# A change to a kernel

A Trainium2 kernel in raw Bass. Each change is traced through the code before it is run; then its result is given, and at the end why.

## The kernel

This version passes the check below. Parts that the changes do not touch are left out, as marked.

~~~python
import math
from contextlib import ExitStack
import numpy as np
import concourse.bass as bass
from concourse import mybir
F32 = mybir.dt.float32
F32R = mybir.dt.float32r
I32 = mybir.dt.int32
BF16 = mybir.dt.bfloat16
ALU = mybir.AluOpType
ACT = mybir.ActivationFunctionType
AXIS = mybir.AxisListType
P = 128
B, S, D, DC = 16, 256, 256, 512
TILES = B * S // P
TS = S // P
DK = D // P
FK = DC // P
GROUP = 512
GT = GROUP // P
HALF = GROUP // 2
NG = B * S // GROUP
HEADS, HD = 8, 32
QH = 4
F = 1024
RANK = 64
CYCLES = 3
LANES = 6
PAIRS = NG * CYCLES // 2
PAIR_ROUND = PAIRS // 2
AHEAD = 2
SMALL = 4
CTXS = 4
PAIRS_A = B // 2
POOL_XS = 4
UNITS = ((2, 3, 4, 5), (6, 7, 8), (9, 10), (11, 12), (13, 14), (15,))
LO = 16
HI = S // LO
QT = S + P
LAG0 = 512
FAR = 1 << 26
LN_EPS = 1e-5
RMS_EPS = 1e-5
LOGP = -0.001
DT = -math.log(-math.expm1(LOGP))
SCALE = 1.0 / math.sqrt(HD)
PARTS = 4
Q_LO, Q_HI, K_HI, K_LO = range(PARTS)
GCOL = 8
MASK_ROW = 3 * HD
STACK_DMAS = 3 * QH + 1
SHIFTS = 2
LEAD = 2
HEAD = 6
KB = 1024
MASKED = -1e30
OUT_BANK = (7, 5)
def group_of(p, u):
    return NG // 2 * (p // PAIR_ROUND) + 2 * (p % 2) + u
def enters(p):
    return 0 <= p < PAIRS and p % PAIR_ROUND < 2
def leaves(p):
    return 0 <= p < PAIRS and p % PAIR_ROUND >= PAIR_ROUND - 2
def entered_before(p):
    return sum(1 for q in range(p) if enters(q))
def left_by(p):
    return 2 * sum(1 for q in range(p + 1) if leaves(q))
def last_item(n):
    p = PAIR_ROUND * (n // (NG // 2)) + PAIR_ROUND - 2 + n % (NG // 2) // 2
    return 2 * p + n % 2
def units_at(p):
    return UNITS[p] if p < len(UNITS) else ()
def turn_bank(b):
    return 6 if b >= AHEAD or b % 2 == 0 else 4
def mix_bank(b):
# ... lines 76 to 81 stand in the diff
    eng.wait_ge(sem, count)
def need_alone(eng, sem, count, passed):
    if isinstance(count, int):
        return need(eng, sem, count)
    eng.wait_ge(sem, count)
    eng.sem_inc(passed, 1)
def over_pairs(eng, n, body):
    body(0, 0)
    body(1, 1)
    with eng.Fori(1, n // 2 - 1) as i:
        body(2 * i, 0)
        body(2 * i + 1, 1)
    body(n - 2, 0)
    body(n - 1, 1)
def over_batches(eng, body):
    for b in range(HEAD):
        body(b, b % 2)
    with eng.Fori(HEAD // 2, B // 2 - 1) as i:
        body(2 * i, 0)
        body(2 * i + 1, 1)
    for b in range(B - 2, B):
        body(b, b % 2)
def enters_late(b):
    return NG // 2 + b - 1 if isinstance(b, int) and 1 <= b <= NG // 2 else None
def beyond(b, n):
    return isinstance(b, int) and b >= n
def is_last(b, n):
    return isinstance(b, int) and b == n - 1
def is_at(b, n):
    return isinstance(b, int) and b == n
def is_first(b):
    return isinstance(b, int) and b == 0
def build(nc, x, ctx_in, lens, mask, g_xattn, g_ffn, w_in, b_in, g_res, g_init,
          cn_w1, cn_b1, cn_w2, cn_b2, cn_w3, cn_b3, cn_w4, cn_b4,
          gc_w1, gc_b1, gc_w2, gc_b2, gc_w3, gc_b3, adaptive_range,
          w_src, b_src, w_tgt, b_tgt, w_out, b_out, u1, v1, b1, u2, v2, b2, out):
    x_dram = x.rearrange("b (k p) d -> b p k d", p=P)
    ctx_dram = ctx_in.rearrange("b (k p) d -> b p k d", p=P)
    out_dram = out.rearrange("(n c) (k p) d -> n p c k d", c=GROUP // S, p=P)
    with ExitStack() as whole:
        def sb(name, shape, dt=F32, stack=whole):
            return stack.enter_context(nc.sbuf_tensor(name, shape, dt))
        def sem(name):
            return whole.enter_context(nc.semaphore(name))
        banks = whole.enter_context(nc.psum_tensor("bank", [P, 8, 512], F32))
        bank = [banks[:, i, :] for i in range(8)]
        x_sb = sb("x_sb", [P, TILES, D])
        mu = sb("mu", [P, TILES])
        rstd = sb("rstd", [P, TILES])
        ident = sb("ident", [P, P])
        lag0_dt = sb("lag0_dt", [P, 1])
        neg_half = sb("neg_half", [P, 2 * TS])
        one_rows = sb("one_rows", [1 + SHIFTS, P])
        sgn = sb("sgn", [P, 1])
        gates = sb("gates", [P, 4])
        mask_b = sb("mask_b", [P, B, S])
        mask_col = sb("mask_col", [P, B, TS])
        gres_col = sb("gres_col", [P, DK])
        bout_b = sb("bout_b", [P, D])
        b2_b = sb("b2_b", [P, D])
        bv_b = sb("bv_b", [P, D])
        arange = sb("arange", [P, 1])
        k_tt = sb("k_tt", [P, 1])
        k_gt = sb("k_gt", [P, 1])
        k_one = sb("k_one", [P, 1])
        wsrcT = sb("wsrcT", [P, FK, 2 * D])
# ... lines 148 to 243 left out
        with ExitStack() as st:
            sb("c_first", [P, 4 * KB + KB // 2], F32, st)
            c_junk = sb("c_junk", [P, TS, QH, S], BF16, st)
            c_nmx = [sb(f"c_nmx{h}", [P, TS, QH], F32, st) for h in range(2)]
            c_sum = [sb(f"c_sum{h}", [P, TS, QH], F32, st) for h in range(2)]
            c_ln = [sb(f"c_ln{h}", [P, TS, QH], F32, st) for h in range(2)]
            c_inv = [sb(f"c_inv{h}", [P, TS, QH], F32, st) for h in range(2)]
            c_fix = [sb(f"c_fix{h}", [P, TS, QH], F32, st) for h in range(2)]
            c_shift = [sb(f"c_shift{h}", [P, TS, SHIFTS, QH], F32R, st) for h in range(2)]
            c_rows = [sb(f"c_rows{h}", [TS * SHIFTS * QH, P], F32R, st) for h in range(2)]
            sb("c_second", [P, 2448 + S], F32, st)
            c_pT = [sb(f"c_pT{h}", [P, QH, TS * S], F32, st) for h in range(2)]
            c_xnT = [sb(f"c_xnT{s}", [P, DK, S], F32, st) for s in range(2)]
            c_upT = [sb(f"c_upT{s}", [P, DK, S], F32, st) for s in range(2)]
            c_stack = [None, sb("c_stack1", [MASK_ROW + 1 + SHIFTS, 2, QH, DK, S], F32R, st)]
            c_stack[0] = sb("c_stack0", [MASK_ROW + 1 + SHIFTS, 2, QH, DK, S], F32R, st)
# ... lines 260 to 268 left out
        with ExitStack() as st:
# ... lines 270 to 276 left out
            d_pT += [sb(f"d_pT{s}", [P, GROUP], F32R, st) for s in range(1, LEAD)]
# ... lines 278 to 316 left out
        c_s_ps, c_mx_ok, c_sum_ok, c_ln_ok, c_inv_ok = (sem("c_" + n) for n in (
            "scores_in_psum", "max_ready", "sums_ready", "log_sums_ready", "inverse_sums_ready"))
        c_fixed, c_shift_hi, c_shift_ok, c_rows_ps, c_rows_ok, c_rows_in = (sem("c_" + n) for n in (
            "shift_chain", "shift_high_ready", "shift_parts_ready", "shift_rows_in_psum", "shift_rows_ready", "shift_rows_in"))
        s_neg, s_onerow, s_ones = sem("mask_rows_ready"), sem("ones_ready"), sem("stack_ones_in")
        c_sT_ps, c_pT_ok, c_up_ps, c_up_ok, c_out_ps, c_xb, c_x3 = (sem("c_" + n) for n in (
# ... lines 323 to 327 left out
        d_xn_ok, d_xT_ps, d_xT_ok, d_p_ps, d_p_ok, d_h_ps, d_h_ok = (sem("d_" + n) for n in (
# ... lines 329 to 383 left out
        def _(sp):
# ... lines 385 to 418 left out
            def stack_c(b, s, thirds):
# ... lines 420 to 424 left out
                if b < 2 and 0 in thirds:
                    sp.wait_ge(s_onerow, 1)
                    sp.dma_start(c_stack[s][MASK_ROW:MASK_ROW + 1 + SHIFTS, :, :, :, :]
                                 .rearrange("p a j g (k t) -> p (a j g k) t", t=P).bitcast(F32),
                                 one_rows[:].unsqueeze(1).to_broadcast([1 + SHIFTS, 2 * QH * DK * TS, P]))\
                        .then_inc(s_ones, 16)
                for c in thirds:
                    first, step = ((Q_HI, K_HI - Q_HI), (Q_LO, K_HI - Q_LO), (Q_HI, K_LO - Q_HI))[c]
                    for j in range(QH):
# ... lines 434 to 437 left out
            def masks_c(b, s):
                if b < 2:
                    sp.wait_ge(s_ones, 16 * (b + 1))
                sp.dma_start(
                    c_stack[s][MASK_ROW:MASK_ROW + 1, 1, :, :, :].rearrange("p j g t -> p (j g) t").bitcast(F32),
                    neg_row[b:b + 1, :].unsqueeze(1).to_broadcast([1, QH * DK, S])).then_inc(c_stack_in, 16)
            def rows_c(b, s, hg):
                sp.wait_ge(c_rows_ok, 2 * b + hg + 1)
                for tc in range(TS):
                    sp.dma_start(
                        c_stack[s][MASK_ROW + 1:MASK_ROW + 1 + SHIFTS, 0, :, hg, tc * P:(tc + 1) * P].bitcast(F32),
                        c_rows[hg][tc * SHIFTS * QH:(tc + 1) * SHIFTS * QH, :].bitcast(F32)).then_inc(c_rows_in, 16)
# ... lines 450 to 455 left out
            for b in range(B):
                if b > 0:
                    rows_c(b - 1, 1 - b % 2, 1)
                if b + 1 < B:
                    stack_c(b + 1, 1 - b % 2, (0, 1))
                rows_c(b, b % 2, 0)
# ... lines 462 to 466 left out
            rows_c(B - 1, 1, 1)
# ... lines 468 to 481 left out
        def _(pool):
# ... lines 483 to 591 left out
            def body_c(b, s):
                if not is_last(b, B):
# ... lines 594 to 601 left out
                if is_at(b, HEAD - 1):
# ... lines 603 to 623 left out
        def _(act):
# ... lines 625 to 647 left out
            def turned_a(b):
                act.wait_ge(a_xsT_ps, b + 1)
                need(act, a_out_ps, b - 1)
                nc.scalar.copy(a_xsT[b % 2][:].rearrange("p c t -> p (c t)"), bank[turn_bank(b)][:])\
# ... lines 652 to 691 left out
            def global_b(p, layer):
# ... lines 693 to 699 left out
                elif layer == 1:
# ... lines 701 to 718 left out
            nc.scalar.copy(gres_col[:], bank[7][:, 4:4 + DK]).then_inc(s_gate, 1)
# ... lines 720 to 765 left out
                unit_a(7)
                unit_a(8)
                layer4_b(0, 0)
                layer4_b(0, 1)
                turned_b(3)
                layer2_b(1, 0)
                layer1_b(1, 1, 1)
                layer1_b(1, 1, 0)
                layer2_b(1, 1)
            def slot_b(p):
                units = units_at(p)
                if p < PAIRS:
                    global_b(p - 1, 0)
                    layer1_b(p, 0, 0)
                    layer1_b(p, 0, 1)
                    global_b(p - 1, 1)
                layer3_b(p - 1)
                global_b(p - 1, 2)
                if units:
                    unit_a(units[0])
                if p < PAIRS:
                    layer1_b(p, 1, 1)
                layer4_b(p - 1, 0)
                layer4_b(p - 1, 1)
                if p == PAIRS:
                    return
                layer1_b(p, 1, 0)
                if len(units) > 1:
                    unit_a(units[1])
                if p in (PAIR_ROUND - 1, PAIR_ROUND):
                    turned_b(group_of(p + 1, 0))
                layer2_b(p, 0)
                layer2_b(p, 1)
                if p in (PAIR_ROUND - 1, PAIR_ROUND):
                    turned_b(group_of(p + 1, 1))
                weights_turned(p)
            def ctxT_c(b, s, h, src=4):
                need(act, c_ctxT_ps, 2 * b + 2 - h)
                need(act, c_v_ps, b - 1)
                nc.scalar.copy(c_ctxT[s][:, 2 * h:2 * h + 2, :].rearrange("p c t -> p (c t)"),
                               bank[src + h][:]).then_inc(c_ctxT_ok, 1)
            def xnTq_c(b, src=5):
                need(act, c_xnT_ps, b + 1)
                need(act, c_q_ps, b)
                need(act, c_xnT_ok, b)
                nc.scalar.copy(c_xnTq[:].rearrange("p c t -> p (c t)"), bank[src][:]).then_inc(c_xnTq_ok, 1)
            def xnT_c(b, s):
                need(act, c_xnTq_ok, b + 1)
                need(act, c_out_ps, b - 1)
                nc.scalar.copy(c_xnT[s][:], c_xnTq[:]).then_inc(c_xnT_ok, 1)
            def sums_c(b, hg, tc):
                n = 2 * b + hg
                need(act, c_mx_ok, TS * n + tc + 1)
                need(act, c_shift_ok, n - 1)
                for j in range(QH):
                    op = nc.scalar.activation(c_junk[:, tc, j, :], scores(tc)[:, j, :], ACT.Exp,
                                              bias=c_nmx[hg][:, tc, j:j + 1],
                                              accum_out=c_sum[hg][:, tc, j:j + 1])
                op.then_inc(c_sum_ok, 1)
            def logs_c(b, hg):
                n = 2 * b + hg
                need(act, c_sum_ok, TS * (n + 1))
                nc.scalar.activation(c_ln[hg][:], c_sum[hg][:], ACT.Ln).then_inc(c_ln_ok, 1)
                need(act, c_ln_ok, n + 1)
                nc.scalar.activation(c_inv[hg][:], c_ln[hg][:], ACT.Exp, scale=-1.0).then_inc(c_inv_ok, 1)
            def rows_c(b, hg):
# ... lines 832 to 838 stand in the diff
                need(act, c_up_ps, n - 1)
                nc.scalar.activation(c_pT[hg][:, :, q * S:(q + 1) * S], scores(q), ACT.Exp).then_inc(c_pT_ok, 1)
            def update_c(b, s, hg):
                need(act, c_up_ps, 2 * b + hg + 1)
                need(act, c_out_ps, b - 1)
                nc.scalar.copy(c_upT[s][:, hg, :], bank[6][:, hg * S:(hg + 1) * S]).then_inc(c_up_ok, 1)
            def v_c(b, s):
                need(act, c_vraw, b + 1)
                need(act, c_up_ps, 2 * (b - 1))
                for k in range(TS):
                    op = nc.scalar.activation(c_v[s][:, k, :], c_vb[:, k, :], ACT.Copy,
                                              scale=mask_col[:, bass.ds(b, 1), k])
                op.then_inc(c_v_ok, 1)
            def xnT_d(n, c):
                need(act, d_xT_ps, 2 * n + 2 - c)
                need(act, d_p_ps, n - 1)
                nc.scalar.copy(d_xnT[n % 2][:, c, :], bank[4 + c][:]).then_inc(d_xT_ok, 1)
            def last_c(b, s):
                rows_c(b - 1, 1)
# ... lines 858 to 873 stand in the diff
                if last:
                    last_c(b, s)
                    return
                if not first:
                    rows_c(b - 1, 1)
                sums_c(b, 0, 0)
                sums_c(b, 0, 1)
                logs_c(b, 0)
                if not first:
                    probsT_c(b - 1, 1, 0)
                if not first:
                    probsT_c(b - 1, 1, 1)
                if ahead:
                    ctxT_c(b + 2, s, 1)
                if not first:
                    update_c(b - 1, 1 - s, 1)
                v_c(b + 1, 1 - s)
                if ahead:
                    ctxT_c(b + 2, s, 0)
                rows_c(b, 0)
                sums_c(b, 1, 0)
                sums_c(b, 1, 1)
                logs_c(b, 1)
                probsT_c(b, 0, 0)
                probsT_c(b, 0, 1)
                xnT_c(b + 1, 1 - s)
                if ahead:
                    xnTq_c(b + 2)
                update_c(b, s, 0)
            first_slot_b()
            second_slot_b()
            for p in range(2, PAIRS - 1):
                slot_b(p)
            act.wait_ge(s_wc, 16 * len(loads_c))
            ctxT_c(0, 0, 1, 5)
            ctxT_c(0, 0, 0, 7)
            xnTq_c(0, 6)
            slot_b(PAIRS - 1)
            xnT_c(0, 0)
            slot_b(PAIRS)
            ctxT_c(1, 1, 1)
            ctxT_c(1, 1, 0)
            v_c(0, 0)
            xnTq_c(1)
            nc.scalar.preload_act_table_set("natural_log_exp_and_others")
            over_batches(act, body_c)
            probsT_c(B - 1, 1, 0)
            probsT_c(B - 1, 1, 1)
            update_c(B - 1, 1, 1)
            act.wait_ge(s_wd, 16 * len(loads_d))
            def hidden_d(n, j):
                m = 4 * n + j
                need(act, d_h_ps, m + 1)
                need(act, d_q_ps, m - 1)
                for e in range(2):
                    op = nc.scalar.activation(d_h[j % 2][:, e, :], bank[2 * (j % 2) + e][:],
                                              ACT.Gelu_apprx_tanh, bias=b1_col[:, 2 * j + e:2 * j + e + 1])
                op.then_inc(d_h_ok, 1)
            def body_d(n):
                hidden_d(n, 0)
                hidden_d(n, 1)
                if n + LEAD < NG:
                    xnT_d(n + LEAD, 1)
                    xnT_d(n + LEAD, 0)
                hidden_d(n, 2)
                hidden_d(n, 3)
# ... lines 940 to 942 left out
        def _(pe):
# ... lines 944 to 1001 left out
            def layer1_b(p, u, h):
# ... lines 1003 to 1010 left out
                elif u == 1:
# ... lines 1012 to 1037 left out
            def global_b(p, layer):
# ... lines 1039 to 1047 left out
                elif layer == 1:
# ... lines 1049 to 1172 left out
                if units:
                    next_unit()
                if p < PAIRS:
                    layer1_b(p, 1, 1)
                layer4_b(p - 1)
                if p == PAIRS:
                    return
                layer1_b(p, 1, 0)
                if len(units) > 1:
                    next_unit()
                if p in (PAIR_ROUND - 1, PAIR_ROUND):
                    turn_b(group_of(p + 1, 0), p + 1)
                layer2_b(p, 0)
                layer2_b(p, 1)
                if p in (PAIR_ROUND - 1, PAIR_ROUND):
                    turn_b(group_of(p + 1, 1), p + 1)
                turn_weights(p)
            first_slot_b()
            second_slot_b()
            for p in range(2, PAIRS - 1):
                slot_b(p)
            def ctxT_c(b, s, h, dst=4):
                need(pe, c_ctx_in[s], 8 * (b - s) + 16)
                if not (isinstance(b, int) and b < 2):
                    need(pe, (c_vraw, c_q_ok)[h], b)
                for c in range(2):
                    for k in range(TS):
                        f = 2 * h + c
                        op = nc.tensor.transpose(bank[dst + h][:, c * S + k * P:c * S + (k + 1) * P],
                                                 c_ctx[s][:, k, f * P:(f + 1) * P], ident[:])
                op.then_inc(c_ctxT_ps, 1)
            def k_c(b, s, dst=4, parts=range(DK)):
                need(pe, c_ctxT_ok, 2 * b + 2)
                for m in parts:
                    for f in range(FK):
                        op = mm(bank[dst][:, m * S:(m + 1) * S], wsrcT[:, f, m * P:(m + 1) * P],
                                c_ctxT[s][:, f, :], start=f == 0, stop=f == FK - 1)
                if DK - 1 in parts:
                    op.then_inc(c_k_ps, 1)
            def xnT_c(b, s, dst=5):
                need(pe, c_xn_ok, b + 1)
                need(pe, c_ctxT_ok, 2 * b + 1)
                for c in range(DK):
                    for k in range(TS):
                        op = nc.tensor.transpose(bank[dst][:, c * S + k * P:c * S + (k + 1) * P],
                                                 c_xn[s][:, k, c * P:(c + 1) * P], ident[:])
                op.then_inc(c_xnT_ps, 1)
            def v_c(b, s, k):
                if k == 0:
                    need(pe, c_k_ok, b + 1)
                for f in range(FK):
                    op = mm(bank[4][:, k * D:(k + 1) * D], c_ctxT[s][:, f, k * P:(k + 1) * P],
                            wsrcT[:, f, D:2 * D], start=f == 0, stop=f == FK - 1)
                if k == TS - 1:
                    op.then_inc(c_v_ps, 1)
            def q_c(b, s, dst=5):
                need(pe, c_xnTq_ok, b + 1)
                for m in range(DK):
                    for c in range(DK):
                        op = mm(bank[dst][:, m * S:(m + 1) * S], wtgtT[:, c, m * P:(m + 1) * P],
                                c_xnTq[:, c, :], start=c == 0, stop=c == DK - 1)
                op.then_inc(c_q_ps, 1)
            def scores_c(b, s, hg):
                n = 2 * b + hg
                need(pe, c_stack_in, 16 * STACK_DMAS * (b + 1))
# ... lines 1238 to 1244 stand in the diff
                        op = mm(scores(tc)[:, j, :], c_stack[s][0:MASK_ROW + 1, 0, j, hg, tc * P:(tc + 1) * P],
                                c_stack[s][0:MASK_ROW + 1, 1, j, hg, :], start=True, stop=True)
                    op.then_inc(c_s_ps, 1)
            def rows_c(b, hg):
                n = 2 * b + hg
# ... lines 1250 to 1264 stand in the diff
                for j in range(QH):
                    op = mm(scores(q)[:, j, :], c_stack[s][rows, 1, j, hg, q * P:(q + 1) * P],
                            c_stack[s][rows, 0, j, hg, :], start=True, stop=True)
                op.then_inc(c_sT_ps, 1)
            def update_c(b, s, hg):
                if is_first(b) and hg == 0:
                    pe.wait_ge(b_x2, NG)
                need(pe, c_pT_ok, TS * (2 * b + hg + 1))
# ... lines 1273 to 1280 stand in the diff
                        h = QH * hg + j
                        op = mm(bank[6][j * HD:(j + 1) * HD, hg * S:(hg + 1) * S],
                                c_v[s][:, q, h * HD:(h + 1) * HD], c_pT[hg][:, j, q * S:(q + 1) * S],
                                start=q == 0, stop=q == TS - 1)
                op.then_inc(c_up_ps, 1)
            def out_part(s, k, f):
                src = c_xnT[s][:, f, :] if f < DK else c_upT[s][:, f - DK, :]
                return mm(bank[7][:, k * D:(k + 1) * D], src[:, k * P:(k + 1) * P], woutT[:, f, :],
                          start=f == 0, stop=f == 2 * DK - 1)
            def out_begin(b, s, k=0):
                if k == 0:
                    need(pe, c_xnT_ok, b + 1)
                    need(pe, c_x3, b)
                for f in range(DK):
                    out_part(s, k, f)
            def out_c(b, s, begun=(0,)):
                need(pe, c_up_ok, 2 * b + 2)
                for k in range(TS):
                    for f in range(DK if k in begun else 0, 2 * DK):
                        op = out_part(s, k, f)
                op.then_inc(c_out_ps, 1)
            def xnT_d(n, c):
                need(pe, d_xn_ok, n + 1)
                if c == 0:
                    pe.wait_ge(c_vraw, B)
# ... lines 1306 to 1311 stand in the diff
                    op = nc.tensor.transpose(bank[4 + c][:, k * P:(k + 1) * P],
                                             d_xn[n % 2][:, k, c * P:(c + 1) * P], ident[:])
                op.then_inc(d_xT_ps, 1)
            def lowrank_d(n):
                if n == 0:
                    pe.wait_ge(s_wd, 16 * len(loads_d))
                need(pe, d_xT_ok, 2 * n + 2)
                for c in range(DK):
                    for half in range(2):
                        op = mm(bank[4][half * RANK:(half + 1) * RANK, 0:HALF], u1_sb[:, c, :],
                                d_xnT[n % 2][:, c, half * HALF:(half + 1) * HALF], start=c == 0, stop=c == DK - 1)
                op.then_inc(d_p_ps, 1)
            def last_c(b, s):
                scores_c(b, s, 0)
# ... lines 1326 to 1344 stand in the diff
                    last_c(b, s)
                    return
                scores_c(b, s, 0)
                if not first:
                    rows_c(b - 1, 1)
                q_c(b + 1, 1 - s)
                v_c(b + 1, 1 - s, 0)
                if first:
                    back_b(NG - 1)
                if not first:
                    scoresT_c(b - 1, 1 - s, 1, 0)
                if ahead:
                    ctxT_c(b + 2, s, 1)
                if not first:
                    out_begin(b - 1, 1 - s)
                    scoresT_c(b - 1, 1 - s, 1, 1)
                v_c(b + 1, 1 - s, 1)
                if not first:
                    update_c(b - 1, 1 - s, 1)
                scores_c(b, s, 1)
                if ahead:
                    ctxT_c(b + 2, s, 0)
                rows_c(b, 0)
                if not first:
                    out_c(b - 1, 1 - s)
                if ahead:
                    k_c(b + 2, s, 4, range(0, 1))
                if is_at(b, B - 2):
                    xnT_d(0, 1)
                    xnT_d(0, 0)
                scoresT_c(b, s, 0, 0)
                scoresT_c(b, s, 0, 1)
                if ahead:
                    k_c(b + 2, s, 4, range(1, DK))
                    xnT_c(b + 2, s)
                if is_at(b, B - 2):
                    lowrank_d(0)
                update_c(b, s, 0)
            pe.wait_ge(s_wT, WT_BANKS)
            ctxT_c(0, 0, 1, 5)
            ctxT_c(0, 0, 0, 7)
            xnT_c(0, 0, 6)
            slot_b(PAIRS - 1)
            pe.wait_ge(c_ctxT_ok, 2)
            q_c(0, 0, 7)
            k_c(0, 0, 6)
            slot_b(PAIRS)
            for k in range(TS):
                for f in range(FK):
                    op = mm(bank[3][:, k * D:(k + 1) * D], c_ctxT[0][:, f, k * P:(k + 1) * P],
                            wsrcT[:, f, D:2 * D], start=f == 0, stop=f == FK - 1)
            op.then_inc(c_v_ps, 1)
            pe.wait_ge(b_x2, NG - 2)
            ctxT_c(1, 1, 1)
            ctxT_c(1, 1, 0)
            back_b(NG - 2)
            k_c(1, 1)
            xnT_c(1, 1)
# ... lines 1403 to 1410 stand in the diff
                for e in range(2):
                    mm(bank[2 * (j % 2) + e][:], v1_hi[:, 2 * j + e, :], d_pT[n % LEAD][:], start=True, stop=False)
                    op = mm(bank[2 * (j % 2) + e][:], v1_lo[:, 2 * j + e, :], d_pT[n % LEAD][:],
                            start=False, stop=True)
                op.then_inc(d_h_ps, 1)
            def second_d(n, j):
                need(pe, d_h_ok, 4 * n + j + 1)
                need(pe, d_q_ok, n)
                for e in range(2):
                    for half in range(2):
                        op = mm(bank[6][half * RANK:(half + 1) * RANK, 0:HALF], u2_sb[:, 2 * j + e, :],
                                d_h[j % 2][:, e, half * HALF:(half + 1) * HALF],
                                start=j == 0 and e == 0, stop=j == 3 and e == 1)
                op.then_inc(d_q_ps, 1)
            def out_d(n, s):
                if n == 0:
                    pe.wait_ge(c_x3, B)
                need(pe, d_q_ok, n + 1)
                need(pe, d_y_ok, 2 * n)
                for k in range(2):
                    for half in range(2):
                        ranks = slice(half * RANK, (half + 1) * RANK)
                        op = mm(bank[OUT_BANK[half]][:, k * D:(k + 1) * D], d_qT[s][ranks, k * P:(k + 1) * P],
                                v2_sb[ranks, :], start=True, stop=True)
                op.then_inc(d_y_ps, 1)
            def body_d(n):
                if n > 0:
                    hidden_d(n, 0)
                    hidden_d(n, 1)
                if n + LEAD < NG:
                    xnT_d(n + LEAD, 1)
                    xnT_d(n + LEAD, 0)
                second_d(n, 0)
                hidden_d(n, 2)
                second_d(n, 1)
                hidden_d(n, 3)
                if n + LEAD < NG:
                    lowrank_d(n + LEAD)
                if n > 0:
                    out_d(n - 1, 1 - n % 2)
                second_d(n, 2)
                second_d(n, 3)
            pe.wait_ge(s_v1, 2)
            pe.wait_ge(c_pT_ok, TS * (2 * B - 1) + 1)
            hidden_d(0, 0)
            pe.wait_ge(c_pT_ok, TS * 2 * B)
            hidden_d(0, 1)
            update_c(B - 1, 1, 1)
            out_c(B - 1, 1)
            for n in range(NG):
                body_d(n)
            out_d(NG - 1, 1)
        @block.vector
        def _(dve):
            v = nc.vector
            v.memset(one_rows[:], 1.0).then_inc(s_onerow, 1)
            v.memset(ones_row[:], 1.0).then_inc(s_bchain, 1)
            v.memset(sgn[0:P // 2, :], 1.0)
            v.memset(sgn[P // 2:P, :], -1.0).then_inc(s_vconst, 1)
            dve.wait_ge(s_lens, 16)
            v.tensor_copy(lens_f[:], lens_i[:]).then_inc(s_bchain, 1)
            dve.wait_ge(s_bchain, 2)
            v.tensor_tensor_scan(bound[:], ones_row[:], lens_f[:], -1.0, ALU.mult, ALU.add).then_inc(s_bchain, 1)
            dve.wait_ge(s_bchain, 3)
            v.tensor_scalar(wrap[:], bound[:], 0.0, float(S), ALU.is_lt, ALU.mult).then_inc(s_vconst, 1)
            dve.wait_ge(s_vconst, 2)
# ... lines 1477 to 1697 left out
                    op = v.scalar_tensor_tensor(dst[:, m, :], src_bank[:, m * S:(m + 1) * S], col[:, m:m + 1],
                                                mask_b[:, bass.ds(b, 1), :].rearrange("p o t -> p (o t)"),
                                                ALU.add, ALU.mult)
                op.then_inc(ok, 1)
            def v_c(b, src=4):
                need(dve, c_v_ps, b + 1)
                need(dve, c_v_ok, b)
                v.tensor_tensor(c_vb[:], bank[src][:].rearrange("p (k d) -> p k d", k=TS),
                                bv_b[:].unsqueeze(1).to_broadcast([P, TS, D]), ALU.add).then_inc(c_vraw, 1)
            def maxima_c(b, s, hg):
                n = 2 * b + hg
                need(dve, c_sum_ok, TS * (n - 1))
                for tc in range(TS):
                    need_alone(dve, c_s_ps, TS * n + tc + 1, s_passed)
                    v.tensor_reduce(c_nmx[hg][:, tc, :], scores(tc), AXIS.X, ALU.max, negate=True)\
                        .then_inc(c_mx_ok, 1)
            def shift_c(b, hg):
                n = 2 * b + hg
                need(dve, c_inv_ok, n + 1)
                v.tensor_tensor(c_fix[hg][:], c_inv[hg][:], c_sum[hg][:], ALU.mult).then_inc(c_fixed, 1)
                need(dve, c_fixed, 3 * n + 1)
                v.scalar_tensor_tensor(c_fix[hg][:], c_fix[hg][:], -1.0, c_ln[hg][:], ALU.add, ALU.add)\
                    .then_inc(c_fixed, 1)
                need(dve, c_fixed, 3 * n + 2)
                v.tensor_tensor(c_fix[hg][:], c_nmx[hg][:], c_fix[hg][:], ALU.subtract).then_inc(c_fixed, 1)
                need(dve, c_rows_ps, n - 1)
                need(dve, c_fixed, 3 * n + 3)
                v.tensor_copy(c_shift[hg][:, :, 0, :], c_fix[hg][:]).then_inc(c_shift_hi, 1)
                need(dve, c_shift_hi, n + 1)
                v.tensor_tensor(c_shift[hg][:, :, 1, :], c_fix[hg][:], c_shift[hg][:, :, 0, :].bitcast(F32),
                                ALU.subtract).then_inc(c_shift_ok, 1)
            def finish_c(b, s):
                need(dve, c_out_ps, b + 1)
                need(dve, c_xb, b + 1)
                xb = x_sb[:, bass.ds(TS * b, TS), :].rearrange("p k d -> p (k d)")
                v.scalar_tensor_tensor(xb, bank[7][:], gates[:, 2:3], xb, ALU.mult, ALU.add).then_inc(c_x3, 1)
                next_moments(b, s, c_nbn, c_nstat, c_next, c_x3)
            def xn_d(n):
                need(dve, d_xT_ps, 2 * (n - 1))
                need(dve, c_next, 4 * (n + 1))
                for k in range(GT):
                    t = bass.ds(GT * n + k, 1)
                    op = v.tensor_scalar(d_xn[n % 2][:, k, :], x_sb[:, t, :].rearrange("p o d -> p (o d)"),
                                         mu[:, t], rstd[:, t], ALU.subtract, ALU.mult)
                op.then_inc(d_xn_ok, 1)
            def lowrank_d(n):
                need(dve, d_p_ps, n + 1)
                need(dve, d_h_ps, 4 * (n - LEAD + 1))
                parts = [slice(half * RANK, (half + 1) * RANK) for half in range(2)]
                tokens = [slice(half * HALF, (half + 1) * HALF) for half in range(2)]
                pT = d_pT[n % LEAD]
                for half in range(2):
                    op = v.tensor_copy(pT[parts[half], tokens[half]], bank[4][parts[half], 0:HALF])
                op.then_inc(d_phi, 1)
                need(dve, d_phi, n + 1)
                for half in range(2):
                    op = v.tensor_tensor(pT[parts[1 - half], tokens[half]], bank[4][parts[half], 0:HALF],
                                         pT[parts[half], tokens[half]].bitcast(F32), ALU.subtract)
                op.then_inc(d_p_ok, 1)
            def xnT_d(n, c):
                need(dve, d_xT_ps, 2 * n + 2 - c)
                need(dve, d_p_ps, n - 1)
                v.tensor_copy(d_xnT[n % 2][:, c, :], bank[4 + c][:]).then_inc(d_xT_ok, 1)
            def last_c(b, s):
                maxima_c(b, s, 0)
                xnT_d(1, 1)
# ... lines 1764 to 1772 stand in the diff
                    last_c(b, s)
                    return
                maxima_c(b, s, 0)
                biased(c_qT, bank[5], bq_col, b + 1, c_q_ps, c_q_ok, c_qlo_ok, b + 1)
                if first:
                    x_b(NG - 1)
                if not first and not beyond(b + 2, B):
                    xn_c(b + 2, s)
                if is_at(b, B - 2):
                    xn_d(0)
                    xn_d(1)
                if not first:
                    shift_c(b, 0)
                v_c(b + 1)
                maxima_c(b, s, 1)
                if first:
                    shift_c(b, 0)
                if enters_late(b) is not None:
                    stats_b(enters_late(b))
                if first:
                    xn_c(b + 2, s)
                if not first:
                    finish_c(b - 1, 1 - s)
                if is_at(b, B - 2):
                    xnT_d(0, 1)
                    xnT_d(0, 0)
                shift_c(b, 1)
                if is_at(b, B - 2):
                    lowrank_d(0)
                if not beyond(b + 2, B):
                    biased(c_kT, bank[4], bk_col, b + 2, c_k_ps, c_k_ok, c_k_split, 2 * (b + 2))
            first_slot_b()
            second_slot_b()
            for p in range(2, PAIRS - 2):
                slot_b(p)
            constants_c()
            dve.wait_ge(b_next, 2)
            xn_c(0, 0)
            xn_c(1, 1)
            slot_b(PAIRS - 2)
            slot_b(PAIRS - 1)
            biased(c_qT, bank[7], bq_col, 0, c_q_ps, c_q_ok, c_qlo_ok, 0)
            biased(c_kT, bank[6], bk_col, 0, c_k_ps, c_k_ok, c_k_split, 0)
            slot_b(PAIRS)
            x_b(NG - 2)
            biased(c_kT, bank[4], bk_col, 1, c_k_ps, c_k_ok, c_k_split, 2)
            over_batches(dve, body_c)
            xn_d(2)
            finish_c(B - 1, 1)
            def second_d(n, s):
                need(dve, d_q_ps, 4 * n + 4)
                need(dve, d_y_ps, n - 1)
                v.tensor_copy(d_qT[s][:], bank[6][:, 0:HALF]).then_inc(d_q_ok, 1)
            def out_d(n):
                need(dve, d_y_ps, n + 1)
                need(dve, d_xb, n + 1)
                for half in range(2):
                    xh = x_sb[:, bass.ds(GT * n + 2 * half, 2), :].rearrange("p k d -> p (k d)")
                    v.scalar_tensor_tensor(xh, bank[OUT_BANK[half]][:], gates[:, 3:4], xh, ALU.mult, ALU.add)\
                        .then_inc(d_y_ok, 1)
            def body_d(n):
                if LEAD < n + LEAD < NG:
                    xn_d(n + LEAD)
                if n + LEAD < NG:
                    lowrank_d(n + LEAD)
# ... lines 1838 to 1864 left out
~~~

## The check

Each version is built for the chip and then run in the instruction-level simulator with its race detector on. The run must end, and the outputs must be finite and agree with the reference within bounds. A version can fail by a data race, a semaphore race, a deadlock, NaN or inf, wrong values, a read of memory that it has not written, or a refusal by the build. The simulator fills memory that was never written with NaN and refuses most reads of bytes that still belong to an earlier tile.

## Change 1, to the kernel above

~~~diff
--- before.py
+++ after.py
@@ -76,6 +76,8 @@
     return 7 if b >= AHEAD or b % 2 == 0 else 5
 def back_banks(n):
     return (4, 5) if n % 2 and n < NG - 1 else (6, 7)
+def rows_bank(b, hg):
+    return 5 if is_last(b, B) and hg == 1 else 6
 def need(eng, sem, count):
     if isinstance(count, int) and count <= 0:
         return
@@ -832,7 +834,7 @@
                 n = 2 * b + hg
                 need(act, c_rows_ps, n + 1)
                 need(act, c_rows_in, 16 * TS * (n - 1))
-                nc.scalar.copy(c_rows[hg][:], bank[6][0:TS * SHIFTS * QH, hg * S:hg * S + P]).then_inc(c_rows_ok, 1)
+                nc.scalar.copy(c_rows[hg][:], bank[rows_bank(b, hg)][0:TS * SHIFTS * QH, hg * S:hg * S + P]).then_inc(c_rows_ok, 1)
             def probsT_c(b, hg, q):
                 n = 2 * b + hg
                 need(act, c_sT_ps, TS * n + q + 1)
@@ -858,16 +860,16 @@
                 sums_c(b, 0, 0)
                 sums_c(b, 0, 1)
                 logs_c(b, 0)
-                probsT_c(b - 1, 1, 0)
-                probsT_c(b - 1, 1, 1)
                 rows_c(b, 0)
-                update_c(b - 1, 1 - s, 1)
                 sums_c(b, 1, 0)
                 sums_c(b, 1, 1)
                 logs_c(b, 1)
+                probsT_c(b - 1, 1, 0)
+                probsT_c(b - 1, 1, 1)
+                rows_c(b, 1)
                 probsT_c(b, 0, 0)
+                update_c(b - 1, 1 - s, 1)
                 probsT_c(b, 0, 1)
-                rows_c(b, 1)
                 update_c(b, s, 0)
             def body_c(b, s):
                 last, first, ahead = is_last(b, B), is_first(b), not beyond(b + 2, B)
@@ -1238,7 +1240,10 @@
                 if isinstance(b, int) and b < 2:
                     pe.wait_ge(s_ones, 16 * (b + 1))
                 for tc in range(TS):
-                    need(pe, c_pT_ok, TS * (n - 2) + tc + 1)
+                    if is_last(b, B) and hg == 1:
+                        pe.wait_ge(c_sum_ok, TS * (n - 1) + tc + 1)
+                    else:
+                        need(pe, c_pT_ok, TS * (n - 2) + tc + 1)
                     if isinstance(n, int) and n == 1:
                         pe.wait_ge(c_sum_ok, tc + 1)
                     for j in range(QH):
@@ -1250,15 +1255,20 @@
                 need(pe, c_shift_ok, n + 1)
                 if isinstance(n, int) and n < 2:
                     pe.wait_ge(b_x2, NG)
-                need(pe, c_up_ok, n - 1 if is_last(b, B) else n)
+                if is_last(b, B) and hg == 1:
+                    pe.wait_ge(d_xT_ok, 2 * LEAD - 1)
+                else:
+                    need(pe, c_up_ok, n - 1 if is_last(b, B) else n)
                 nc.tensor.transpose(
-                    bank[6][0:TS * SHIFTS * QH, hg * S:hg * S + P],
+                    bank[rows_bank(b, hg)][0:TS * SHIFTS * QH, hg * S:hg * S + P],
                     c_shift[hg][:].rearrange("p k a j -> p (k a j)").bitcast(F32), ident[:]).then_inc(c_rows_ps, 1)
             def scoresT_c(b, s, hg, q):
                 n = 2 * b + hg
-                need(pe, c_rows_in, 16 * TS * (n + 1))
-                if is_last(b, B) and hg == 1:
-                    need(pe, c_pT_ok, TS * n + q + 1 - TS)
+                need(pe, c_rows_in, 16 * TS * (n + (2 if is_at(b, B - 2) and hg == 1 else 1)))
+                if is_last(b, B):
+                    pe.wait_ge(c_pT_ok, TS * n + q + 1 - TS)
+                elif is_at(b, B - 2) and hg == 1:
+                    pe.wait_ge(c_sum_ok, TS * (n + 2) + q + 1)
                 else:
                     need(pe, c_sum_ok, TS * (n + 1) + q + 1)
                 rows = slice(0, MASK_ROW + 1 + SHIFTS)
@@ -1273,8 +1283,6 @@
                 need(pe, c_v_ok, b + 1)
                 if is_at(b, B - 2) and hg == 1:
                     pe.wait_ge(c_rows_ok, 2 * B - 1)
-                if is_last(b, B) and hg == 0:
-                    pe.wait_ge(c_rows_ok, 2 * B)
                 need(pe, c_up_ok, 2 * b + hg)
                 for q in range(TS):
                     for j in range(QH):
@@ -1306,6 +1314,8 @@
                     need(pe, d_p_ok, n)
                 else:
                     pe.wait_ge(c_q_ok, B)
+                    if n == LEAD:
+                        pe.wait_ge(c_rows_ok, 2 * B)
                     need(pe, d_xT_ok, 2 * n - 1)
                     need(pe, d_y_ok, 2 * (n - LEAD - 1))
                 for k in range(GT):
@@ -1326,19 +1336,21 @@
                 rows_c(b - 1, 1)
                 xnT_d(1, 1)
                 xnT_d(1, 0)
-                out_begin(b - 1, 1 - s, 0)
-                scoresT_c(b - 1, 1 - s, 1, 0)
+                out_begin(b - 1, 1 - s)
                 lowrank_d(1)
-                scoresT_c(b - 1, 1 - s, 1, 1)
                 rows_c(b, 0)
                 scores_c(b, s, 1)
+                scoresT_c(b - 1, 1 - s, 1, 0)
+                scoresT_c(b - 1, 1 - s, 1, 1)
+                scoresT_c(b, s, 0, 0)
+                rows_c(b, 1)
                 update_c(b - 1, 1 - s, 1)
+                scoresT_c(b, s, 0, 1)
                 out_c(b - 1, 1 - s)
-                scoresT_c(b, s, 0, 0)
-                out_begin(b, s, 0)
-                scoresT_c(b, s, 0, 1)
-                rows_c(b, 1)
+                scoresT_c(b, s, 1, 0)
                 update_c(b, s, 0)
+                scoresT_c(b, s, 1, 1)
+                out_begin(b, s)
             def body_c(b, s):
                 last, first, ahead = is_last(b, B), is_first(b), not beyond(b + 2, B)
                 if last:
@@ -1403,8 +1415,6 @@
             pe.wait_ge(c_vraw, 1)
             pe.wait_ge(b_ok[3], 2 * PAIRS)
             over_batches(pe, body_c)
-            scoresT_c(B - 1, 1, 1, 0)
-            scoresT_c(B - 1, 1, 1, 1)
             def hidden_d(n, j):
                 need(pe, d_p_ok, n + 1)
                 need(pe, d_h_ok, 4 * n + j - 1)
@@ -1764,9 +1774,9 @@
                 xnT_d(1, 0)
                 shift_c(b, 0)
                 maxima_c(b, s, 1)
+                lowrank_d(1)
+                shift_c(b, 1)
                 finish_c(b - 1, 1 - s)
-                shift_c(b, 1)
-                lowrank_d(1)
             def body_c(b, s):
                 last, first = is_last(b, B), is_first(b)
                 if last:
~~~

### Trace

1. Hunks in order.
- `rows_bank(b, hg)` is new: bank 5 for batch 15, hg 1, otherwise bank 6.
- ACT `rows_c` reads that bank.
- ACT `last_c`: sums 31 now precede both `probsT_c(14, 1, *)`. `rows_c(15,1)` comes before `probsT_c(15,0,0)`, and `update_c(14,..)` comes after it.
- PE `scores_c` for n=31 waits on `c_sum_ok` instead of `c_pT_ok`.
- PE `rows_c` for n=31 waits `d_xT_ok` >= 3 and writes bank 5.
- PE `scoresT_c` has new counts for n=29, 30, 31.
- PE `update_c` loses the `c_rows_ok` 32 wait.
- PE `xnT_d(2,1)` gains that wait.
- PE `last_c` is reordered, and the two trailing `scoresT_c` calls move into it.
- DVE `last_c`: `lowrank_d(1)` and `shift_c(15,1)` now come before `finish_c(14)`.

2. Names and shapes. With B=16, `over_batches` passes integers for batches 14 and 15, so `is_last` works there. In `last_c`, `rows_c(b - 1, 1)` has b=14 and keeps bank 6. The new destination is bank 5, partitions 0:16, columns 256:384, fp32. This is one bank, and ACT may read it.

3. Score banks: does each new occupant wait for the previous readers? PE order is now scores 30, scores 31, scoresT 29 q0 q1, scoresT 30 q0, scoresT 30 q1, scoresT 31 q0, scoresT 31 q1. The body of `scores(tc)` is left out, but it is indexed by tc or q alone.
- Scores 30 wait for `c_pT_ok` 57/58, the reads of scoresT 28.
- Scores 31 wait for `c_sum_ok` 2*30+tc+1 = 61/62. `sums_c` waits `c_mx_ok` first, so DVE has also finished with 30.
- ScoresT 29 wait for `c_sum_ok` 63/64, the last reads of scores 31.
- ScoresT 30 wait for `c_pT_ok` 59/60, and scoresT 31 for 61/62.
- `hidden_d(0,0)` waits 63 and `hidden_d(0,1)` waits 64, which are the reads of scoresT 31.
The chain covers every reuse. `c_sT_ps` still rises in order of n: 59, 60, 61, 62, 63, 64.

4. Shared DMA semaphore `c_rows_in`. PE `rows_c(15,0)` now runs before any scoresT 29, so SP can have the DMAs of n=29 and n=30 in flight together. The DMA page of the Trainium skill warns that a later DMA's increments can fill an earlier wait. A wait of 960 would therefore be unsafe. The new line gives n=29 `16 * TS * (n + 2)` = 32*31 = 992, the full total of both sets. ScoresT 30 also waits 992.
The second scoresT 30 can overlap the DMAs of n=31, but PE had already seen 992 before it issued `rows_c(15,1)`, so those increments cannot be what meets it. ScoresT 31 waits 1024, everything.
ACT `rows_c(15,0)` waits 928, which PE had reached at scoresT 28 before transposing n=29. ACT `rows_c(15,1)` waits 960 only after `c_rows_ps` 32, and that transpose follows PE's 992. No partial count is used.

5. Bank 6. Transpose n=30 could meet ACT's copy of rows 29, since the scoresT 29 wait no longer separates them. `rows_c(15,0)` needs `c_shift_ok` 31, hence `c_inv_ok` 31, from an ACT instruction behind `rows_c(14,1)` in the queue. The PSUM and tensor-engine pages call ACT's queue strict FIFO, so the copy is finished. Its `c_up_ok` 29 covers the read of update 28.
Update 29 waits `c_rows_ok` 31 and `c_up_ok` 29. Update 30 waits `c_up_ok` 30. Update 31 waits 31. With rows 31 in bank 5, the deleted `c_rows_ok` 32 wait had nothing left to guard there.

6. Bank 5. The earlier occupant is `xnT_d(1,1)`. DVE reads it and raises `d_xT_ok` to 2*1+1 = 3, exactly the count `2 * LEAD - 1`. q of batch 15 was already closed by `c_q_ok` B. The next writer is `xnT_d(2,1)` in `body_d(0)`, where n == LEAD waits `c_rows_ok` 32, after ACT's copy. `out_d(0)` on banks 7 and 5 is later still.

7. Deadlock walk.
- PE: scores 30, rows 29, xnT 1, out_begin 14 (`c_x3` 14, from slot 14), lowrank 1 (`d_xT_ok` 4, DVE before shift 30), rows 30, scores 31.
- ACT: rows 29, sums 30, logs 30, rows 30, sums 31, logs 31. Nothing here needs scoresT 29.
- DVE: maxima 30, xnT 1, shift 30, maxima 31, lowrank 1 (`d_p_ps` 2, already issued), shift 31 (`c_inv_ok` 32), finish 14.
- PE scoresT 29 gets `c_rows_in` 992 from ACT rows 30 and sums 63/64. ACT then does probsT 29.
- PE scoresT 30 q0 needs 59. Rows 31 need `c_shift_ok` 32. ACT rows 31 follows.
- PE update 29 needs `c_pT_ok` 60. ACT probsT 30 q0 needs `c_up_ps` 29, from slot 14. ACT update 29 needs 30. PE scoresT 30 q1 needs 60.
- `out_c(14)` needs `c_up_ok` 30, given before ACT's probsT 30 q1. ScoresT 31 q0 needs 61. Update 30 needs 62. ScoresT 31 q1 needs 62.
- `out_begin(15)` needs `c_x3` 15. `finish_c(14)` is no longer behind anything open, apart from `c_xb`, whose Pool code is left out.
- After the slot, ACT probsT 31 needs `c_up_ps` 30, then PE hidden, then update 31.
No cycle appears.

8. SBUF reuse.
- `c_pT[1]` is rewritten at n=31 after `c_up_ps` 30, when update 29 has read it.
- `c_pT[0]` at n=30 follows update 28.
- `c_rows[1]` at n=31 follows the landing of DMA set 29.
- `c_shift[1]` waits `c_rows_ps` 30.
- `c_sum[1]` and `c_ln[1]` are protected by `c_shift_ok` 30, and `c_nmx[1]` by DVE's waits for `c_sum_ok` 60 and `c_fixed` 90.
- `c_stack[0]` is read later than before. The printed SP loop loads no batch 16 into it, and `s_wd` was already complete for `lowrank_d(0)` in slot 14.

9. DVE `lowrank_d(1)` writes `d_pT[1]` earlier. Formerly `c_inv_ok` 32 in shift 31 stood before it; now sums 31 may still be writing `c_junk`. Does `d_pT[1]` share bytes with `c_junk` or the small c buffers? `c_first` holds 4608 floats, which would fit d_xn, d_xnT and `d_pT[0]` (2048+2048+512). The lines placing `d_pT[1]` are left out. It may lie in `c_second`, in a dead c buffer, or on `c_junk`, and the printed lines do not decide. The risk stays open and is not shown to be a fault.

10. Weighing. Every printed bank, count and order closes. The riskiest visible access is transpose 31 into bank 5, closed by `pe.wait_ge(d_xT_ok, 2 * LEAD - 1)` before and `pe.wait_ge(c_rows_ok, 2 * B)` after. The remaining doubt is the earlier write of `d_pT[1]` against ACT's sums, which would be a data race if the overlay is unlucky. The forecast is a pass.

Verdict before the run: it passes the check (chance of passing: 70 in 100).

### Result

The version passed the check. It also gave the right result on a Trainium2 chip.

## Why change 1 passed

A near version failed with a semaphore race:

~~~text
SemaphoreRace: SP (I-569) increments semaphore 206:c_shift_rows_in from 960 to 976 and is not ordered after PE (I-5161)'s wait for it >= 960, which can be met by SP (I-566) (incremented it to 944), SP (I-567) (incremented it to 960) and also by SP (I-567) (incremented it to 960) and this update: on hardware the wait may pass after either.
~~~

From that version to this one:

~~~diff
--- before.py
+++ after.py
@@ -1265,5 +1265,5 @@
             def scoresT_c(b, s, hg, q):
                 n = 2 * b + hg
-                need(pe, c_rows_in, 16 * TS * (n + 1))
+                need(pe, c_rows_in, 16 * TS * (n + (2 if is_at(b, B - 2) and hg == 1 else 1)))
                 if is_last(b, B):
                     pe.wait_ge(c_pT_ok, TS * n + q + 1 - TS)
~~~

The place most likely to break was `c_rows_in`, where each score half adds `TS` DMAs of 16, or 32. In the old `last_c`, PE issued both `scoresT_c(b - 1, 1 - s, 1, ...)` calls, each waiting for 16\*2\*30 = 960, before `rows_c(b, 0)`. The transpose for n=30, and so its DMAs, came after those waits.

Change 1 moves `rows_c(b, 0)` ahead and lets ACT copy rows 30 before probsT 29. SP can then have the DMAs of n=29 and n=30 in flight together. The near version still waited for 960. Its message shows that case: I-567 brings the semaphore to 960, and I-569 then moves it from 960 to 976, unordered after PE's wait. I-569 is likely the first DMA of n=30. The rule comes from the message and the skill's DMA page: when DMAs in flight share a semaphore, later increments can fill an earlier wait.

The passing line adds 2 for batch 14, hg 1, and waits for 16\*2\*31 = 992, the whole total of both sets. The set of n=31 cannot contribute, because PE transposes it only after having seen 992. The larger count causes no deadlock, because ACT reaches rows 30 without needing scoresT 29.

The trace in hindsight. The forecast was right, and step 4 decided it: it names 960 as unsafe and recounts 32\*31 = 992. The counts of steps 3 and 5 to 8 agree with the printed code on recounting. Step 1 is false on one point, without effect on the forecast: it lists n=31 among the new `scoresT_c` counts, but n=31 keeps its old waits (`c_rows_in` 1024, `c_pT_ok` 61/62), and only n=29 and n=30 change. Step 9 rested on left-out lines, the placement of `d_pT[1]`, and its fit into `c_first` used shapes not printed. The pass settles that doubt for the checker, and the chip run gave the right result. Step 7 left `c_xb` to unprinted Pool code, and step 3 the body of `scores(tc)`; the pass shows no deadlock or race from either.

To carry over. When a reordering lets a later group of DMAs start before the wait for an earlier group on the same semaphore, check that, unless increments that the waiting engine already knows to have landed meet the wait (as for ACT's 960 behind PE's 992), the wait asks for the full total of the earlier group and of every later group whose increments are ordered neither after the wait nor after the increments it counts, and that reaching this total does not depend on the waiting instruction.
